# A change to a kernel

A Trainium2 kernel in raw Bass. Each change is traced through the code before it is run; then its result is given, and at the end why.

## The inputs

From the reference program:

~~~python
kernel_name = 'mk_vit_tower_d1_tok_img768_r4_dd4955'
~~~

The reference program's inputs, by name, type and shape:

~~~text
x: float32 [64, 3, 112, 112]
L0_tok_ln_gamma: float32 [3840]
L0_tok_ln_beta: float32 [3840]
L0_tok_W: float32 [3840, 192]
L0_tok_b: float32 [192]
L0_attn_w_attn: float32 [192, 576]
L0_attn_b_attn: float32 [576]
L0_attn_w_proj: float32 [192, 192]
L0_attn_b_proj: float32 [192]
L0_ffn_Ws: float32 [192, 8]
L0_ffn_bs: float32 [8]
L0_ffn_W1: float32 [8, 192, 768]
L0_ffn_b1: float32 [8, 768]
L0_ffn_W2: float32 [8, 768, 192]
L0_ffn_b2: float32 [8, 192]
~~~

## The kernel

This version passes the check below. Parts that the changes do not touch are left out, as marked.

~~~python
from collections import namedtuple
from contextlib import ExitStack
import concourse.bass as bass
from concourse import mybir
from concourse.alu_op_type import AluOpType as ALU
F32 = mybir.dt.float32
BF16 = mybir.dt.bfloat16
I32 = mybir.dt.int32
U32 = mybir.dt.uint32
ACT = mybir.ActivationFunctionType
AX = mybir.AxisListType.X
IMAGES, CH, SIDE, PATCH = 64, 3, 112, 16
GRID = SIDE // PATCH
SEQ = GRID * GRID
TOKENS = IMAGES * SEQ
DIM = 192
HALF = DIM // 2
HEADS, DH = 12, 16
GROUPS, HG = 2, 6
EXPERTS, FFN = 8, 768
SHIFTS = 5
PATCH_DIM = PATCH * PATCH * SHIFTS * CH
LN_EPS = 1e-5
PAIRS = IMAGES // 2
SLOT = 64
PAIR_TOKENS = 2 * SEQ
SPAN = SEQ + SLOT
BLOCKS = -(-TOKENS // 128)
LAST_ROWS = TOKENS - (BLOCKS - 1) * 128
CHUNKS = 8
MULTIPLICITIES = (5, 4, 3, 1)
TILE = 128
TILES = (TOKENS + EXPERTS * (TILE - 1)) // TILE
FT = FFN // 128
FH = FT // 2
ROW = 2 * DIM
VALUES = 5
INDEX, PROB = slice(0, 2), slice(2, 5)
EARLY = PAIRS - 4
SKIP = 8192
Step = namedtuple("Step", "n half par quad ring")
def window():
    pixels = []
    for r in range(-1, PATCH + 1):
        for q in range(-1, PATCH + 1):
            if 0 <= r < PATCH or 0 <= q < PATCH:
                m = sum(0 <= r + dr < PATCH and 0 <= q + dq < PATCH
                        for dr, dq in ((0, 0), (0, 1), (0, -1), (1, 0), (-1, 0)))
                pixels += [(m, r, q, c) for c in range(CH)]
    place, multiplicity, base = {}, [], 0
    for m in MULTIPLICITIES:
# ... lines 52 to 56 left out
        base += rows
    return place, multiplicity
WINDOW, MULTIPLICITY = window()
KROWS = len(MULTIPLICITY)
SHIFTED = sum(m > 1 for m in MULTIPLICITY)
LOAD_ROWS = 128
LOAD_SHIFTED = -(-SHIFTED // 16) * 16
_at = 0
def _columns(n):
    global _at
    _at += n
    return slice(_at - n, _at)
C_IDENT = _columns(128)
C_IOTA = _columns(128)
C_BEFORE = _columns(128)
C_HEADS = _columns(HG)
C_FIRST = _columns(EXPERTS)
C_PAIR = _columns(PAIRS)
C_MEAN = _columns(1)
C_VALID = _columns(1)
C_JUNK = _columns(1)
C_TOKEN = _columns(1)
C_PICK = _columns(1)
C_POWER = _columns(1)
C_EPS = _columns(1)
C_WIDTH = _at
def at_least(eng, sem, value):
    if not isinstance(value, int) or value > 0:
        eng.wait_ge(sem, value)
FIRST_BLOCK = Step(0, 0, 0, 0, 0)
def is_first(step):
    return isinstance(step.n, int) and step.n == 0
def fixed_steps(i, count):
    def at(k):
        n = i + k
        return Step(n, n // 2, n % 2, n // 4, n % 4) if 0 <= n < count else None
    return at
def moving_steps(j, u):
    def at(k):
        c = 5 + u + k
        return Step(j * 4 + c, j * 2 + c // 2, c % 2, j + c // 4, c % 4)
    return at
def blocks_loop(eng, body):
    trips = (BLOCKS - 8) // 4
    for i in range(-3, 5):
        body(fixed_steps(i, BLOCKS))
    with eng.Fori(0, trips) as j:
        for u in range(4):
            body(moving_steps(j, u))
    for i in range(5 + 4 * trips, BLOCKS - 1):
        body(fixed_steps(i, BLOCKS))
def pairs_loop(eng, body, block_body, blocks_first=False):
    for i in range(-1, 5):
        steps = [(body, fixed_steps(i, PAIRS))]
        if 0 <= i < 4:
            steps.insert(0 if blocks_first else 1, (block_body, fixed_steps(BLOCKS - 1 + i, BLOCKS)))
        for step, at in steps:
            step(at)
    with eng.Fori(0, (PAIRS - 8) // 4) as j:
        for u in range(4):
            body(moving_steps(j, u))
    for i in range(PAIRS - 3, PAIRS + 3):
        body(fixed_steps(i, PAIRS))
def tiles_loop(eng, body):
    for i in range(-2, 5):
        body(fixed_steps(i, TILES))
    with eng.Fori(0, (TILES - 8) // 4) as j:
        for u in range(4):
            body(moving_steps(j, u))
    for i in range(TILES - 3, TILES + 1):
        body(fixed_steps(i, TILES))
def build(nc, consts, xcol, wtok, gamma_beta, tok_b, wqkv, wproj, wrouter, w1, b1, w2, b2, out):
    assert PAIRS % 4 == 0 and TILES % 4 == 0
    with ExitStack() as ctx:
        def sb(name, shape, dt=F32):
            return ctx.enter_context(nc.sbuf_tensor(name, shape, dt))
        def bank(name):
            return ctx.enter_context(nc.psum_tensor(name, [128, 512], F32))
        def sem(name):
            return ctx.enter_context(nc.semaphore(name))
        h0_dram = nc.dram_tensor("token_h0", [TOKENS, DIM], F32, kind="Internal").ap()
        rows_dram = nc.dram_tensor("token_rows", [TOKENS, ROW], F32, kind="Internal").ap()
        out_rows = out.rearrange("b s d -> (b s) d")
        cst = sb("cst", [128, C_WIDTH])
        ident = cst[:, C_IDENT]
        gb = sb("gb", [KROWS, 2, CHUNKS, SHIFTS])
        gam, bet = gb[:, 0], gb[:, 1]
        tokb = sb("tokb", [1, DIM])
        ones = sb("ones", [128, 128])
        weff = sb("weff", [KROWS, CHUNKS, DIM + 1])
        c1 = sb("c1", [128, DIM])
        c0 = sb("c0", [128, DIM])
        wqkv_sb = sb("wqkv_sb", [HALF + 1, 2, 3 * DIM])
        wproj_sb = sb("wproj_sb", [HALF + 1, 2, DIM])
        wrouter_sb = sb("wrouter_sb", [HALF + 1, 2, EXPERTS])
        w2_sb = sb("w2_sb", [128, EXPERTS, FT, DIM])
        wt_in = w2_sb[:].rearrange("k e f d -> k (e f) d")[:, 0:CHUNKS * SHIFTS, :]\
# ... lines 154 to 185 left out
        logits = sb("logits", [128, PAIRS, EXPERTS])
        qk_ps, v_ps, s0_ps, s1_ps, pt0_ps, pt1_ps, o_ps, t3_ps = (
            bank(n) for n in ("qk_ps", "v_ps", "s0_ps", "s1_ps", "pt0_ps", "pt1_ps", "o_ps", "t3_ps"))
        s_ps, pt_ps = (s0_ps, s1_ps), (pt0_ps, pt1_ps)
        pj_ps = o_ps[:, 256:256 + DIM]
        lg_ps = t3_ps[:, 256:256 + EXPERTS]
        y_ps, t1_ps, c1_ps, c0_ps = (pt0_ps, pt1_ps, v_ps, o_ps), t3_ps, s0_ps, s1_ps
        r_mx = sb("r_mx", [128, PAIRS])
        r_sh = sb("r_sh", [128, PAIRS, EXPERTS])
# ... lines 195 to 240 left out
        g = [sb(f"g{i}", [128, ROW]) for i in range(4)]
        gT = sb("gT", [128, 2, 128])
        hT = [sb(f"hT{i}", [128, FT, TILE]) for i in range(2)]
        yb = sb("yb", [128, DIM])
        g_at = [sb(f"g_at{i}", [128, 1], U32) for i in range(4)]
        s_at = [sb(f"s_at{i}", [128, 1], U32) for i in range(2)]
        res = [sb(f"res{i}", [128, DIM]) for i in range(2)]
        consts_in, gb_in, wq_in, w2_in = sem("consts_in"), sem("gb_in"), sem("wq_in"), sem("w2_in")
        b1_in = sem("b1_in")
        wt_in_sem = [sem(f"wt_in{c}") for c in range(CHUNKS)]
# ... lines 251 to 281 left out
        g_in = [sem(f"g_in{i}") for i in range(4)]
        gt_mm, gT_done, up_mm, gelu_done, down_mm = (
            sem("gt_mm"), sem("gT_done"), sem("up_mm"), sem("gelu_done"), sem("down_mm"))
        yb_done, res_done = sem("yb_done"), sem("res_done")
        g_at_done, s_at_done = sem("g_at_done"), sem("s_at_done")
        res_out = [sem(f"res_out{i}") for i in range(2)]
        waited = [sem("waited_dve"), sem("waited_pool")]
        def apart(eng):
            eng.sem_inc(waited[0 if eng is nc.vector else 1], 1)
        def tile_values(eng, values, ready):
            for n in range(0, PAIRS, 8):
                for v in range(values.start, values.stop):
                    ins = eng.tensor_tensor(tile_v[:, n:n + 8, v, :], tile_oh[:, n:n + 8, :],
                                            vals[:, n:n + 8, v].unsqueeze(2).to_broadcast([128, 8, TILES]), ALU.mult)
                ins.then_inc(ready, 1)
        block = ctx.enter_context(nc.Block())
        @block.sync
        def _(sp):
            sp.dma_start(gb[:], gamma_beta).then_inc(gb_in, 16)
            for c in range(CHUNKS):
                sp.dma_start(wt_in[:, c, 0], wtok[:, c, 0]).then_inc(wt_in_sem[c], 16)
                sp.dma_start(wt_in[0:LOAD_SHIFTED, c, 1:], wtok[0:LOAD_SHIFTED, c, 1:]).then_inc(wt_in_sem[c], 16)
            def load_x(b):
                at_least(sp, tok_mm, b.n - 3)
                at_least(sp, sq_done, b.n - 3)
                src = xcol[bass.ds(b.n, 1)].rearrange("a k c t -> (a k) c t")
                sp.dma_start(x_in_mem[b.ring], src).then_inc(x_in[b.ring], 16)
            def store_embedding(b):
                sp.wait_ge(hb_done, b.n + 1)
                rows = LAST_ROWS if isinstance(b.n, int) and b.n == BLOCKS - 1 else 128
                sp.dma_start(h0_dram[bass.ds(b.n * 128, rows), :], hb[b.par][0:rows, :]).then_inc(hb_out[b.par], 16)
            def block_body(block):
                if b := block(3):
                    load_x(b)
                if b := block(-1):
                    store_embedding(b)
            blocks_loop(sp, block_body)
            def load_second_layer(p):
                if isinstance(p.n, int) and p.n == 0:
                    sp.wait_ge(c0_half_mm, 1)
                    sp.wait_ge(centred, CHUNKS)
                    sp.dma_start(b2_sb[:], b2.unsqueeze(0).to_broadcast([128, EXPERTS, DIM])).then_inc(w2_in, 16)
                    sp.dma_start(b1_sb[:], b1).then_inc(b1_in, 16)
                width = EXPERTS * FT * DIM // PAIRS
                part = bass.ds(p.n * width, width)
                sp.dma_start(w2_sb[:].rearrange("k e f d -> k (e f d)")[:, part],
                             w2.rearrange("k e f d -> k (e f d)")[:, part]).then_inc(w2_in, 16)
            def load_embedding(p):
                if isinstance(p.n, int) and p.n == 0:
                    for i in range(2):
                        sp.wait_ge(hb_out[i], 16 * ((BLOCKS + 1 - i) // 2))
                at_least(sp, h1_done, p.n - 3)
                for a in range(2):
                    sp.dma_start(h0[p.ring][a * SLOT:a * SLOT + SEQ, :],
                                 h0_dram[bass.ds(p.n * PAIR_TOKENS + a * SEQ, SEQ), :]).then_inc(h0_in[p.ring], 16)
            def store_rows(p):
                sp.wait_ge(xn2_done, p.n + 1)
                for a in range(2):
                    sp.dma_start(rows_dram[bass.ds(p.n * PAIR_TOKENS + a * SEQ, SEQ), :],
                                 row[p.par][a * SLOT:a * SLOT + SEQ, :]).then_inc(row_out[p.par], 16)
            def body(pair):
                if p := pair(-1):
                    load_embedding(p)
                if p := pair(0):
                    load_second_layer(p)
                if p := pair(-3):
                    store_rows(p)
            pairs_loop(sp, body, block_body, blocks_first=True)
            sp.wait_ge(eid_done, 1)
            def tile_body(tile):
                if t := tile(2):
                    at_least(sp, up_mm, 2 * (t.n - 1))
                    e = sp.value_load(eid[0:1, bass.ds(t.n, 1)], min_val=0, max_val=EXPERTS - 1)
                    sp.dma_start(w1s[t.par], w1[bass.ds(e, 1)].rearrange("e k f -> (e k) f"))\
                        .then_inc(w1_in[t.par], 16)
            tiles_loop(sp, tile_body)
            for i in range(2):
                sp.wait_ge(row_out[i], 32 * (PAIRS // 2))
                sp.wait_ge(res_out[i], 16 * (TILES // 2))
        @block.tensor
        def _(pe):
            def sum_beta(first):
                for s in range(SHIFTS):
                    for i in range(2):
                        c = first + i
                        if s == 0:
                            pe.wait_ge(wt_in_sem[c], 32)
                        rows = KROWS if s == 0 else SHIFTED
                        mm = pe.matmul(c0_ps[i * 64:(i + 1) * 64, 0:DIM],
                                       bet[0:rows, c, s:s + 1].to_broadcast([rows, 64]), wt_in[0:rows, c, s, :],
                                       start=(first == 0 and s == 0), stop=(first == CHUNKS - 2 and s == SHIFTS - 1))
                return mm
            pe.wait_ge(init_done, 1)
            pe.wait_ge(gb_in, 16)
            for c in range(CHUNKS):
                if c % 2 == 0 and c < CHUNKS - 2:
                    sum_beta(c)
                pe.wait_ge(weff_step, 2 * (SHIFTS - 1) * (c // 2 + 1) - 1 + c % 2)
# ... lines 380 to 383 left out
            def fold_beta():
                pe.wait_ge(c0_half_sb, 1)
                pe.wait_ge(consts_in, 32)
                pe.matmul(c0_ps[:, 256:256 + DIM], cst[:, C_PICK].to_broadcast([128, 128]), c0_half[:, :],
                          start=True, stop=False)
                pe.matmul(c0_ps[:, 256:256 + DIM], ones[0:1, :], tokb[:, :], start=False, stop=True).then_inc(c0_mm, 1)
            def tokens(b):
                pe.wait_ge(x_in[b.ring], 16 * (b.quad + 1))
                at_least(pe, hb_done, b.n - 3)
                y = y_ps[b.ring]
                for c in range(CHUNKS):
                    if isinstance(b.n, int) and b.n == 0:
                        pe.wait_ge(centred, c + 1)
                    pe.matmul(y[:, 0:DIM + 1], xt[b.ring][:, c, :], weff[:, c, :],
                              start=(c == 0), stop=(c == CHUNKS - 1))
                pe.wait_ge(sqr_done, b.n + 1)
                pe.matmul(y[:, DIM + 1:DIM + 2], sqr[b.par][:, :], cst[0:KROWS, C_MEAN],
                          start=True, stop=True).then_inc(tok_mm, 1)
            def turn(src, dst, n, ready, done):
                pe.wait_ge(ready, n + 1)
                for k in range(2):
                    mm = pe.transpose(dst[0:HALF, k * 128:(k + 1) * 128],
                                      src[:, k * HALF:(k + 1) * HALF], ident)
                mm.then_inc(done, 1)
            def block_body(block):
                if b := block(0):
                    tokens(b)
                    if isinstance(b.n, int) and b.n == 0:
                        fold_beta()
                if b := block(-3):
                    at_least(pe, xnT_done, b.n)
                    if isinstance(b.n, int) and b.n == BLOCKS - 1:
                        pe.wait_ge(lg_done, 1)
                    turn(xn[b.par], t1_ps, b.n, xn_done, t1_mm)
            blocks_loop(pe, block_body)
            def project_qk(p):
                pe.wait_ge(xp_done, p.n + 1)
                at_least(pe, qk_sb, p.n)
                for m in range(2 * GROUPS):
                    for k in range(2):
                        kr = HALF + 1 - k
                        mm = pe.matmul(qk_ps[0:HALF, m * PAIR_TOKENS:(m + 1) * PAIR_TOKENS],
                                       wqkv_sb[0:kr, k, m * HALF:(m + 1) * HALF], xp[p.par][0:kr, k, 0:PAIR_TOKENS],
                                       start=(k == 0), stop=(k == 1))
                mm.then_inc(qk_mm, 1)
            def project_v(p, a):
                if a == 0:
                    if isinstance(p.n, int) and p.n == 0:
                        pe.wait_ge(hb_done, BLOCKS - 2)
                    at_least(pe, v_sb, p.n)
                for odd in range(2):
                    w = slice(2 * DIM + odd * HALF, 2 * DIM + (odd + 1) * HALF)
                    for k in range(2):
                        kr = HALF + 1 - k
                        mm = pe.matmul(v_ps[odd * SLOT:(odd + 1) * SLOT, a * HALF:(a + 1) * HALF],
                                       xp[p.par][0:kr, k, a * SEQ:a * SEQ + SLOT], wqkv_sb[0:kr, k, w],
                                       start=(k == 0), stop=(k == 1))
                if a == 1:
                    mm.then_inc(v_mm, 1)
            def scores(p):
                pe.wait_ge(km_done, p.n + 1)
                for gr in range(GROUPS):
                    at_least(pe, ssub, 2 * p.n - 1 + gr)
                    for a in range(2):
                        mm = pe.matmul(s_ps[gr][a * SLOT:(a + 1) * SLOT, 0:HG * SEQ],
                                       qk[p.par][:, 2 * gr, a * SEQ:a * SEQ + SLOT],
                                       km[:, gr, a].rearrange("k h t -> k (h t)"), start=True, stop=True)
                    mm.then_inc(s_mm, 1)
            def turn_probs(p):
                for gr in range(GROUPS):
                    pe.wait_ge(p_done, 2 * p.n + 1 + gr)
                    at_least(pe, pt_sb, 2 * p.n - 1 + gr)
                    for i in range(HG // 2):
                        hp = gr * (HG // 2) + i
                        mm = pe.transpose(pt_ps[gr][:, i * 128:(i + 1) * 128],
                                          pr[:, 2 * hp:2 * hp + 2, :].rearrange("p h t -> p (h t)"), ident)
                    mm.then_inc(pt_mm, 1)
            def mix(p):
                pe.wait_ge(v_sb, p.n + 1)
                at_least(pe, h1_done, p.n)
                for hp in range(HG):
                    if hp % (HG // 2) == 0:
                        pe.wait_ge(pt_sb, 2 * p.n + 1 + hp // (HG // 2))
                    row0, half = hp % 3 * 2 * DH, hp // 3
                    for a in range(2):
                        at = half * 128 + a * SLOT
                        mm = pe.matmul(o_ps[row0:row0 + 2 * DH, at:at + SEQ], vb[p.ring][:, a, hp, :],
                                       prT[:, hp, a * SLOT:a * SLOT + SEQ], start=True, stop=True)
                mm.then_inc(pv_mm, 1)
            def project(p):
                pe.wait_ge(oT_done, p.n + 1)
                for k in range(2):
                    kr = HALF + 1 - k
                    mm = pe.matmul(pj_ps, oT[0:kr, k, :], wproj_sb[0:kr, k, :],
                                   start=(k == 0), stop=(k == 1))
                mm.then_inc(pj_mm, 1)
            def router(p):
                pe.wait_ge(x2T_done, p.n + 1)
                for k in range(2):
                    kr = HALF + 1 - k
                    mm = pe.matmul(lg_ps, x2T[0:kr, k, :], wrouter_sb[0:kr, k, :],
                                   start=(k == 0), stop=(k == 1))
                mm.then_inc(lg_mm, 1)
            def body(pair):
                if p := pair(0):
                    if isinstance(p.n, int) and p.n == 0:
                        pe.wait_ge(wq_in, 16 * 3)
                    project_qk(p)
                if p := pair(-1):
                    scores(p)
                if p := pair(-2):
                    if isinstance(p.n, int) and p.n == 0:
                        pe.wait_ge(hb_done, BLOCKS)
                    turn_probs(p)
                if p := pair(0):
                    project_v(p, 0)
                if p := pair(-2):
                    mix(p)
                if p := pair(-3):
                    if isinstance(p.n, int) and p.n < 2:
                        pe.wait_ge(xnT_done, BLOCKS - 1 + p.n)
                    at_least(pe, lg_done, p.n)
                    turn(row[p.par], t3_ps, p.n, xn2_done, t3_mm)
                if p := pair(0):
                    project_v(p, 1)
                if p := pair(-2):
                    project(p)
                if p := pair(-3):
                    router(p)
# ... lines 513 to 518 left out
            def place(values, dst, ready, done):
                for n in range(PAIRS):
                    if n % 8 == 0:
                        pe.wait_ge(slots_ready, n // 8 + 1)
                        pe.wait_ge(ready, n // 8 + 1)
                    mm = pe.matmul(dst[:, 0:TILES * (values.stop - values.start)], slot_oh[:, n, :],
                                   tile_v[:, n, values, :].rearrange("p v t -> p (v t)"),
                                   start=(n == 0), stop=(n == PAIRS - 1))
                mm.then_inc(done, 1)
# ... lines 528 to 531 left out
            def turn_rows(t):
                pe.wait_ge(g_in[t.ring], 16 * (t.quad + 1))
                at_least(pe, gT_done, t.n)
                pe.transpose(t3_ps[:, 0:128], g[t.ring][:, 0:128], ident)
                pe.transpose(t3_ps[0:DIM - 128, 128:256], g[t.ring][:, 128:DIM], ident).then_inc(gt_mm, 1)
            def up(t):
                pe.wait_ge(gT_done, t.n + 1)
                if isinstance(t.n, int) and t.n == 1:
                    pe.wait_ge(prob_read, 1)
                pe.wait_ge(w1_in[t.par], 16 * (t.half + 1))
                for hb in range(2):
                    at_least(pe, gelu_done, 2 * (t.n - 2) + 1 + hb)
                    for i in range(FH):
                        f = hb * FH + i
                        pe.matmul(h_ps[t.par][hb][:, i * TILE:(i + 1) * TILE], w1s[t.par][:, f * 128:(f + 1) * 128],
                                  gT[:, 0, :], start=(i == 0), stop=False, skip_group_check=True)
                for i in range(FH):
                    for hb in range(2):
                        r = slice(hb * 64, hb * 64 + 64)
                        mm = pe.matmul(h_ps[t.par][hb][:, i * TILE:(i + 1) * TILE],
                                       w1s[t.par][r, FFN + i * 128:FFN + (i + 1) * 128], gT[r, 1, :],
                                       start=False, stop=True, skip_group_check=True)
                        if i == FH - 1:
                            mm.then_inc(up_mm, 1)
            def down(t):
                e = pe.value_load(eid[0:1, bass.ds(t.n, 1)], min_val=0, max_val=EXPERTS - 1)
                at_least(pe, yb_done, t.n - 1)
                for f in range(FT):
                    if f % FH == 0:
                        pe.wait_ge(gelu_done, 2 * t.n + 1 + f // FH)
                    mm = pe.matmul(out_ps[t.par][:, 0:DIM], hT[t.par][:, f, :],
                                   w2_sb[:, bass.ds(e, 1), f, :].rearrange("p e d -> p (e d)"),
                                   start=(f == 0), stop=(f == FT - 1))
                mm.then_inc(down_mm, 1)
            def tile_body(tile):
                if t := tile(0):
                    up(t)
                    if isinstance(t.n, int) and t.n == 0:
                        place(PROB, v_ps, prob_ready, prob_placed)
                if t := tile(1):
                    turn_rows(t)
                if t := tile(-1):
                    down(t)
            pe.wait_ge(eid_done, 1)
            tiles_loop(pe, tile_body)
        @block.scalar
        def _(act):
            act.dma_start(tokb[:], tok_b.rearrange("(a d) -> a d", a=1)).then_inc(consts_in, 16)
            act.wait_ge(gb_in, 16)
            for c in range(CHUNKS):
                if c == 1:
                    act.dma_start(cst[:], consts).then_inc(consts_in, 16)
                act.wait_ge(wt_in_sem[c], 32)
                act.activation(weff[:, c, 0:DIM], wt_in[0:KROWS, c, 0, :], ACT.Copy, scale=gam[:, c, 0:1])\
                    .then_inc(weff_first, 1)
            def square(b):
                act.wait_ge(x_in[b.ring], 16 * (b.quad + 1))
                at_least(act, sqr_done, b.n - 1)
                act.activation(sq[b.par][:], xt[b.ring], ACT.Square).then_inc(sq_done, 1)
            square(FIRST_BLOCK)
            act.wait_ge(c0_half_mm, 1)
            act.copy(c0_half[:], c0_ps[:, 0:DIM]).then_inc(c0_half_sb, 1)
            act.dma_start(wqkv_sb[:], wqkv).then_inc(wq_in, 16)
            act.dma_start(wproj_sb[:], wproj).then_inc(wq_in, 16)
            act.dma_start(wrouter_sb[:], wrouter).then_inc(wq_in, 16)
            def copy_block(b):
                act.wait_ge(t1_mm, b.n + 1)
                act.copy(xnT[:, :, bass.ds(b.n * 128, 128)],
                         t1_ps[0:HALF, 0:256].rearrange("k (a t) -> k a t", a=2)).then_inc(xnT_done, 1)
            def copy_pair(p):
                act.wait_ge(xnT_done, min(BLOCKS, (p.n * PAIR_TOKENS + SPAN - 1) // 128 + 1)
                            if isinstance(p.n, int) else BLOCKS)
                at_least(act, v_mm, p.n - 1)
                act.copy(xp[p.par][0:HALF, :, :], xnT[:, :, bass.ds(p.n * PAIR_TOKENS, SPAN)]).then_inc(xp_done, 1)
            def copy_turned(dst, src, ready, used, n, done):
                act.wait_ge(ready, n + 1)
                at_least(act, used, n)
                act.copy(dst[0:HALF, :, :].rearrange("k a t -> k (a t)"), src[0:HALF, 0:256]).then_inc(done, 1)
            def exps(p, gr):
                act.wait_ge(ssub, 2 * p.n + 1 + gr)
                at_least(act, p_done, 2 * p.n - 1 + gr)
                act.activation(ex[:, gr], ss[:, gr], ACT.Exp, scale=float(DH) ** -0.5).then_inc(exp_done, 1)
            def copy_qk(p):
                act.wait_ge(qk_mm, p.n + 1)
                at_least(act, s_mm, 2 * p.n - 2)
                at_least(act, km_done, p.n - 1)
                act.copy(qk[p.par][:, :, 0:PAIR_TOKENS],
                         qk_ps[0:HALF, 0:4 * PAIR_TOKENS].rearrange("k (m t) -> k m t", m=4)).then_inc(qk_sb, 1)
            def copy_probs(p):
                at_least(act, pv_mm, p.n)
                for gr in range(GROUPS):
                    act.wait_ge(pt_mm, 2 * p.n + 1 + gr)
                    act.copy(prT[:, gr * 3:gr * 3 + 3, :].rearrange("p h s -> p (h s)"),
                             pt_ps[gr][:, 0:384]).then_inc(pt_sb, 1)
            def copy_mixed(p):
                act.wait_ge(pv_mm, p.n + 1)
                at_least(act, pj_mm, p.n)
                def tokens_of(x):
                    return x.rearrange("k (h a t) -> k h a t", h=2, a=2)[:, :, :, 0:SEQ]
                act.copy(tokens_of(oT[0:HALF, :, :].rearrange("k h t -> k (h t)")), tokens_of(o_ps[0:HALF, 0:256]))\
                    .then_inc(oT_done, 1)
            act.wait_ge(init_done, 1)
            def block_body(block):
                if (b := block(2)) and not is_first(b):
                    square(b)
                if b := block(-3):
                    copy_block(b)
            blocks_loop(act, block_body)
            def body(pair):
                if p := pair(0):
                    copy_qk(p)
                if p := pair(-2):
                    copy_probs(p)
                if p := pair(-1):
                    exps(p, 0)
                if p := pair(-2):
                    copy_mixed(p)
                if p := pair(-3):
                    copy_turned(x2T, t3_ps, t3_mm, lg_mm, p.n, x2T_done)
                if p := pair(-1):
                    exps(p, 1)
                if p := pair(1):
                    copy_pair(p)
            pairs_loop(act, body, block_body)
            act.wait_ge(r_exp, 2)
            act.activation(r_ex[:], r_sh[:], ACT.Exp).then_inc(r_exp, 1)
            def gelus(t):
                h_ps = ((s0_ps, s1_ps), (qk_ps, v_ps))
                e = act.value_load(eid[0:1, bass.ds(t.n, 1)], min_val=0, max_val=EXPERTS - 1)
                at_least(act, down_mm, t.n - 1)
                for hb in range(2):
                    act.wait_ge(up_mm, 2 * t.n + 1 + hb)
                    for i in range(FH):
                        f = hb * FH + i
                        ins = act.activation(hT[t.par][:, f, :], h_ps[t.par][hb][:, i * TILE:(i + 1) * TILE], ACT.Gelu,
                                             bias=b1_sb[:, bass.ds(e * FT + f, 1)])
                    ins.then_inc(gelu_done, 1)
            def copy_rows(t):
                act.wait_ge(gt_mm, t.n + 1)
                at_least(act, up_mm, 2 * t.n)
                act.copy(gT[:, 0, :], t3_ps[:, 0:128])
                for r in (slice(0, DIM - 128), slice(DIM - 128, 128)):
                    last = act.copy(gT[r, 1, :], t3_ps[0:DIM - 128, 128:256])
                last.then_inc(gT_done, 1)
            def tile_body(tile):
                if t := tile(0):
                    gelus(t)
                if t := tile(1):
                    copy_rows(t)
            act.wait_ge(eid_done, 1)
            act.wait_ge(b1_in, 16)
            tiles_loop(act, tile_body)
        @block.gpsimd
        def _(pool):
            for x in h0:
                x_zero = pool.memset(x[:], 0.0)
            x_zero.then_inc(h0_zero, 1)
            pool.wait_ge(init_done, 1)
            pool.wait_ge(consts_in, 32)
            def mask_k(p):
                pool.wait_ge(qk_sb, p.n + 1)
                at_least(pool, s_mm, 2 * p.n)
                heads = cst[0:HALF, C_HEADS].unsqueeze(2).to_broadcast([HALF, HG, SEQ])
                for gr in range(GROUPS):
                    for a in range(2):
                        k = qk[p.par][:, 2 * gr + 1, a * SEQ:(a + 1) * SEQ].unsqueeze(1).to_broadcast([HALF, HG, SEQ])
                        last = pool.tensor_tensor(km[:, gr, a], k, heads, ALU.mult)
                last.then_inc(km_done, 1)
            def divide(p):
                for gr in range(GROUPS):
                    pool.wait_ge(rden_done, 2 * p.n + 1 + gr)
                    at_least(pool, pt_mm, 2 * p.n - 1 + gr)
                    pool.tensor_tensor(pr[:, gr * HG:(gr + 1) * HG, 0:SEQ], ex[:, gr],
                                       rden[:, gr].unsqueeze(2).to_broadcast([128, HG, SEQ]), ALU.mult)\
                        .then_inc(p_done, 1)
            def inverse_deviation(mv, ve, rs, n, ready, ve_sem, done):
                pool.wait_ge(ready, n + 1)
                pool.tensor_tensor(ve[:], mv[:, 1:2], cst[:, C_EPS], ALU.add).then_inc(ve_sem, 1)
                pool.wait_ge(ve_sem, n + 1)
                pool.tensor_tensor(rs[:], ve[:], cst[:, C_POWER], ALU.pow).then_inc(done, 1)
            def token_deviation(p):
                pool.wait_ge(st_done, p.n + 1)
                pool.tensor_tensor(tok_m2[:], tok_st[:, 0:1], tok_st[:, 0:1], ALU.mult).then_inc(m2_done, 1)
                pool.wait_ge(m2_done, p.n + 1)
                pool.tensor_tensor(tok_var[:], tok_st[:, 1:2], tok_m2[:], ALU.subtract).then_inc(var_done, 1)
                pool.wait_ge(var_done, p.n + 1)
                pool.tensor_tensor(tok_rs[:], tok_var[:], cst[:, C_POWER], ALU.pow).then_inc(tok_rstd, 1)
            def block_body(block):
                if b := block(-1):
                    token_deviation(b)
                    inverse_deviation(mv1, ve1, rs1, b.n, mv1_done, ve1_done, rs1_done)
            blocks_loop(pool, block_body)
            def body(pair):
                if p := pair(-3):
                    inverse_deviation(mv2, ve2, rs2, p.n, mv2_done, ve2_done, rs2_done)
                if p := pair(0):
                    mask_k(p)
                if p := pair(-1):
                    divide(p)
# ... lines 731 to 736 left out
            def gather(t):
                at_least(pool, res_done, t.n - 3)
                apart(pool)
                pool.tensor_copy(g_at[t.ring][:], gather_at[:, bass.ds(t.n, 1)]).then_inc(g_at_done, 1)
                pool.wait_ge(g_at_done, t.n + 1)
                apart(pool)
                pool.indirect_dma_start(g[t.ring][:, :], None, rows_dram[:, :],
                                        bass.IndirectOffsetOnAxis(ap=g_at[t.ring][:, 0:1], axis=0))\
                    .then_inc(g_in[t.ring], 16)
            def scatter(t):
                pool.wait_ge(res_done, t.n + 1)
                at_least(pool, res_out[t.par], t.half * 16)
                apart(pool)
                pool.tensor_copy(s_at[t.par][:], scatter_at[:, bass.ds(t.n, 1)]).then_inc(s_at_done, 1)
                pool.wait_ge(s_at_done, t.n + 1)
                apart(pool)
                pool.indirect_dma_start(out_rows, bass.IndirectOffsetOnAxis(ap=s_at[t.par][:, 0:1], axis=0),
                                        res[t.par][:, :], None, bounds_check=TOKENS - 1, oob_is_err=False)\
                    .then_inc(res_out[t.par], 16)
            def tile_body(tile):
                if t := tile(3):
                    gather(t)
                if t := tile(-1):
                    scatter(t)
            gather(Step(0, 0, 0, 0, 0))
            tiles_loop(pool, tile_body)
        @block.vector
        def _(dve):
            dve.memset(ones[:], 1.0)
# ... lines 766 to 773 left out
            for v in vb:
                dve.memset(v[0:SLOT, :, :, DH:2 * DH], 0.0)
                last = dve.memset(v[SLOT:128, :, :, 0:DH], 0.0)
            last.then_inc(init_done, 1)
            dve.wait_ge(gb_in, 16)
            step = 0
# ... lines 780 to 793 left out
            def sum_squares(b):
                dve.wait_ge(sq_done, b.n + 1)
                at_least(dve, tok_mm, b.n - 1)
                dve.tensor_reduce(sqr[b.par][:, :], sq[b.par][:].rearrange("k c t -> k t c"), AX, ALU.add).then_inc(sqr_done, 1)
# ... lines 798 to 804 left out
            def shift_scores(p, gr):
                dve.wait_ge(s_mm, 2 * p.n + 1 + gr)
                v = s_ps[gr][:, 0:HG * SEQ].rearrange("p (h t) -> p h t", h=HG)
                dve.tensor_reduce(smx[:, gr], v, AX, ALU.max).then_inc(smax, 1)
                dve.wait_ge(smax, 2 * p.n + 1 + gr)
                at_least(dve, exp_done, 2 * p.n - 1 + gr)
                dve.tensor_tensor(ss[:, gr], v, smx[:, gr].unsqueeze(2).to_broadcast([128, HG, SEQ]),
                                  ALU.subtract).then_inc(ssub, 1)
            def sum_exps(p, gr):
                dve.wait_ge(exp_done, 2 * p.n + 1 + gr)
                dve.tensor_reduce(den[:, gr], ex[:, gr], AX, ALU.add).then_inc(den_done, 1)
                dve.wait_ge(den_done, 2 * p.n + 1 + gr)
                at_least(dve, p_done, 2 * p.n - 1 + gr)
                dve.reciprocal(rden[:, gr], den[:, gr]).then_inc(rden_done, 1)
            def copy_logits(p):
                dve.wait_ge(lg_mm, p.n + 1)
                dve.tensor_copy(logits[:, bass.ds(p.n, 1), :].rearrange("p a e -> p (a e)"),
                                lg_ps).then_inc(lg_done, 1)
            def copy_v(p):
                dve.wait_ge(v_mm, p.n + 1)
                at_least(dve, pv_mm, p.n - 3)
                v = v_ps[:, 0:DIM].rearrange("p (a h d) -> p a h d", a=2, h=HG)
                dve.tensor_copy(vb[p.ring][0:SLOT, :, :, 0:DH], v[0:SLOT])
                dve.tensor_copy(vb[p.ring][SLOT:128, :, :, DH:2 * DH], v[SLOT:128])\
                    .then_inc(v_sb, 1)
            def statistics(p, src, bn, mv, src_done, bn_sem, mv_sem):
                dve.wait_ge(src_done, p.n + 1)
                dve.bn_stats(bn[:], src).then_inc(bn_sem, 1)
                dve.wait_ge(bn_sem, p.n + 1)
                apart(dve)
                dve.bn_aggr(mv[:], bn[:]).then_inc(mv_sem, 1)
            def add_residual(p):
                dve.wait_ge(pj_mm, p.n + 1)
                dve.wait_ge(h0_in[p.ring], 32 * (p.quad + 1))
                at_least(dve, row_out[p.par], p.half * 32)
                at_least(dve, t3_mm, p.n - 1)
                dve.tensor_tensor(row[p.par][:, DIM:ROW], pj_ps, h0[p.ring][:], ALU.add).then_inc(h1_done, 1)
                statistics(p, row[p.par][:, DIM:ROW], bn2, mv2, h1_done, bn2_done, mv2_done)
            def second_norm(p):
                dve.wait_ge(mv2_done, p.n + 1)
                dve.wait_ge(rs2_done, p.n + 1)
                dve.tensor_scalar(row[p.par][:, 0:DIM], row[p.par][:, DIM:ROW], mv2[:, 0:1], rs2[:, 0:1],
                                  ALU.subtract, ALU.mult).then_inc(xn2_done, 1)
            def token_statistics(b):
                dve.wait_ge(tok_mm, b.n + 1)
                y = y_ps[b.ring]
                dve.tensor_copy(tok_st[:, 0:1], y[:, DIM:DIM + 1])
                dve.tensor_scalar(tok_st[:, 1:2], y[:, DIM + 1:DIM + 2], LN_EPS, None, ALU.add).then_inc(st_done, 1)
            def embed(b):
                if isinstance(b.n, int) and b.n == 0:
                    dve.wait_ge(c0_mm, 1)
                    dve.tensor_copy(c0[:], c0_ps[:, 256:256 + DIM]).then_inc(c0_sb, 1)
                    dve.wait_ge(c0_sb, 1)
                dve.wait_ge(tok_rstd, b.n + 1)
                at_least(dve, hb_out[b.par], b.half * 16)
                dve.scalar_tensor_tensor(out=hb[b.par][:], in0=y_ps[b.ring][:, 0:DIM], scalar=tok_rs[:, 0:1], in1=c0[:],
                                         op0=ALU.mult, op1=ALU.add).then_inc(hb_done, 1)
                statistics(b, hb[b.par][:], bn1, mv1, hb_done, bn1_done, mv1_done)
            def first_norm(b):
                dve.wait_ge(mv1_done, b.n + 1)
                at_least(dve, t1_mm, b.n - 1)
                dve.wait_ge(rs1_done, b.n + 1)
                dve.tensor_scalar(xn[b.par][:], hb[b.par][:], mv1[:, 0:1], rs1[:, 0:1],
                                  ALU.subtract, ALU.mult).then_inc(xn_done, 1)
            def block_body(block):
                if b := block(-1):
                    token_statistics(b)
                if (b := block(1)) and not is_first(b):
                    sum_squares(b)
                if b := block(-2):
                    first_norm(b)
                if b := block(-1):
                    embed(b)
            blocks_loop(dve, block_body)
# ... lines 879 to 883 left out
            def issue(ins):
                done[0] += 1
                ins.then_inc(r_step, 1)
            def need(step):
                dve.wait_ge(r_step, step)
            def step_(ins):
                issue(ins)
                need(done[0])
            def first_choices(n0, n1):
                pairs = slice(n0, n1)
                def over(x):
                    return x.unsqueeze(2).to_broadcast([128, n1 - n0, EXPERTS])
                dve.wait_ge(lg_done, n1)
                step_(dve.tensor_reduce(r_mx[:, pairs], logits[:, pairs], AX, ALU.max))
                dve.tensor_tensor(r_sh[:, pairs], logits[:, pairs], over(r_mx[:, pairs]), ALU.subtract).then_inc(r_exp, 1)
                step_(dve.tensor_tensor(r_eq[:, pairs], logits[:, pairs], over(r_mx[:, pairs]), ALU.is_equal))
                step_(dve.tensor_tensor(r_w[:, pairs], r_eq[:, pairs],
                                        cst[:, C_FIRST].unsqueeze(1).to_broadcast([128, n1 - n0, EXPERTS]), ALU.mult))
                step_(dve.tensor_reduce(r_wm[:, pairs], r_w[:, pairs], AX, ALU.max))
                dve.tensor_tensor(r_ohb[:, pairs], r_w[:, pairs], over(r_wm[:, pairs]), ALU.is_equal).then_inc(r_counts, 1)
            def body(pair):
                if p := pair(-3):
                    add_residual(p)
                if p := pair(-1):
                    shift_scores(p, 0)
                if p := pair(-3):
                    second_norm(p)
                    if isinstance(p.n, int) and p.n == PAIRS - 2:
                        first_choices(0, EARLY)
                if p := pair(-1):
                    shift_scores(p, 1)
                    sum_exps(p, 0)
                if p := pair(0):
                    copy_v(p)
                if p := pair(-1):
                    sum_exps(p, 1)
                if p := pair(-3):
                    copy_logits(p)
# ... lines 922 to 938 left out
            issue(dve.tensor_tensor(r_start[:], r_end[:], r_nt[:], ALU.subtract))
            issue(dve.tensor_tensor(r_ends[:], r_end[:].unsqueeze(1).to_broadcast([128, TILES, EXPERTS]),
                                    cst[:, C_IOTA][:, 0:TILES].unsqueeze(2).to_broadcast([128, TILES, EXPERTS]),
                                    ALU.is_le))
            need(done[0] - 1)
# ... lines 944 to 947 left out
            need(done[0] - 1)
            issue(dve.tensor_tensor(r_off2[:], r_off[:], r_base[:].unsqueeze(1).to_broadcast([128, PAIRS, EXPERTS]),
                                    ALU.add))
            need(done[0] - 1)
# ... lines 952 to 959 left out
            step_(dve.scalar_tensor_tensor(out=r_div[:], in0=r_divi[:], scalar=1.0,
                                           in1=cst[:, C_JUNK].to_broadcast([128, PAIRS]),
                                           op0=ALU.mult, op1=ALU.add))
            dve.tensor_tensor(tile_oh[:], r_div[:].unsqueeze(2).to_broadcast([128, PAIRS, TILES]),
                              iota_b[:, 0:TILES].unsqueeze(1).to_broadcast([128, PAIRS, TILES]), ALU.is_equal)\
                .then_inc(places_done, 1)
            for n in range(0, PAIRS, 8):
                dve.tensor_tensor(slot_oh[:, n:n + 8, :], r_mod[:, n:n + 8].unsqueeze(2).to_broadcast([128, 8, 128]),
                                  iota_b[:].unsqueeze(1).to_broadcast([128, 8, 128]), ALU.is_equal).then_inc(slots_ready, 1)
            dve.wait_ge(index_placed, 1)
            step_(dve.tensor_copy(got[:, INDEX], o_ps[:, 0:2 * TILES].rearrange("p (v t) -> p v t", v=2)))
            dve.tensor_scalar(g_empty[:], got[:, 0], 0.0, float(SKIP), ALU.is_equal, ALU.mult)
            step_(dve.scalar_tensor_tensor(out=g_idx[:], in0=got[:, 1], scalar=float(PAIR_TOKENS), in1=got[:, 0],
                                           op0=ALU.mult, op1=ALU.add))
            dve.tensor_scalar(gather_at[:], g_idx[:], -1.0, 0.0, ALU.add, ALU.max)
            dve.scalar_tensor_tensor(out=scatter_at[:], in0=g_idx[:], scalar=-1.0, in1=g_empty[:],
                                     op0=ALU.add, op1=ALU.add).then_inc(idx_done, 1)
            dve.wait_ge(r_exp, 3)
            step_(dve.tensor_reduce(r_den[:], r_ex[:], AX, ALU.add))
            step_(dve.reciprocal(r_prob[:], r_den[:]))
            step_(dve.tensor_copy(vals[:, :, 2], r_prob[:]))
            step_(dve.tensor_tensor(r_res[:], r_prob[:], vals[:, :, 2], ALU.subtract))
            step_(dve.tensor_copy(vals[:, :, 3], r_res[:]))
            step_(dve.tensor_tensor(r_res2[:], r_res[:], vals[:, :, 3], ALU.subtract))
            step_(dve.tensor_copy(vals[:, :, 4], r_res2[:]))
            tile_values(dve, PROB, prob_ready)
            dve.wait_ge(prob_placed, 1)
            dve.tensor_copy(got[:, PROB], v_ps[:, 0:3 * TILES].rearrange("p (v t) -> p v t", v=3)).then_inc(prob_read, 1)
            dve.wait_ge(prob_read, 1)
            step_(dve.tensor_tensor(g_p12[:], got[:, 2], got[:, 3], ALU.add))
            step_(dve.tensor_tensor(prob[:], g_p12[:], got[:, 4], ALU.add))
            out_ps = (pt0_ps, pt1_ps)
            dve.wait_ge(w2_in, 16 * (PAIRS + 1))
            def tile_body(tile):
                if t := tile(-1):
                    e = dve.value_load(eid[0:1, bass.ds(t.n, 1)], min_val=0, max_val=EXPERTS - 1)
                    dve.wait_ge(down_mm, t.n + 1)
                    at_least(dve, res_done, t.n)
                    dve.tensor_tensor(yb[:], out_ps[t.par][:, 0:DIM],
                                      b2_sb[:, bass.ds(e, 1), :].rearrange("p e d -> p (e d)"), ALU.add).then_inc(yb_done, 1)
                    dve.wait_ge(yb_done, t.n + 1)
                    at_least(dve, res_out[t.par], t.half * 16)
                    dve.scalar_tensor_tensor(out=res[t.par][:], in0=yb[:], scalar=prob[:, bass.ds(t.n, 1)],
                                             in1=g[t.ring][:, DIM:ROW], op0=ALU.mult, op1=ALU.add).then_inc(res_done, 1)
            tiles_loop(dve, tile_body)
def constants():
    import numpy as np
    c = np.zeros((128, C_WIDTH), np.float32)
    p = np.arange(128)
    c[:, C_IDENT] = np.eye(128)
    c[:, C_IOTA] = p[None, :]
    c[:, C_BEFORE] = np.where((p[:, None] >= p[None, :]) & (p % SLOT < SEQ)[:, None], -1, 0)
    c[:, C_HEADS] = p[:, None] // DH == np.arange(HG)[None, :]
    c[:, C_FIRST] = EXPERTS - np.arange(EXPERTS)[None, :]
    c[:, C_PAIR] = np.arange(PAIRS)[None, :]
    c[:KROWS, C_MEAN] = np.asarray(MULTIPLICITY, np.float64)[:, None] / PATCH_DIM
    c[:, C_VALID] = (p % SLOT < SEQ)[:, None]
    c[:, C_JUNK] = (p % SLOT >= SEQ)[:, None] * 64.0
# ... lines 1018 to 1020 left out
    c[:, C_EPS] = LN_EPS
    return c
def lay_out(inputs):
    import numpy as np
    a = {k: np.asarray(v) for k, v in inputs.items()}
    x = a["x"]
    f32 = x.dtype
    padded = np.zeros((IMAGES, CH, SIDE + 2, SIDE + 2), f32)
    padded[:, :, 1:-1, 1:-1] = x
    tokens = np.zeros((LOAD_ROWS, CHUNKS, BLOCKS * 128), f32)
    for (r, q, c), (chunk, k) in WINDOW.items():
        v = padded[:, c, r + 1:r + 1 + SIDE:PATCH, q + 1:q + 1 + SIDE:PATCH]
        tokens[k, chunk, :TOKENS] = v[:, :GRID, :GRID].reshape(-1)
    xcol = tokens.reshape(LOAD_ROWS, CHUNKS, BLOCKS, 128).transpose(2, 0, 1, 3)
    moves = ((0, 0), (0, -1), (0, 1), (-1, 0), (1, 0))
    w = a["L0_tok_W"].reshape(PATCH, PATCH, SHIFTS, CH, DIM)
    gb = np.stack([a[n].reshape(PATCH, PATCH, SHIFTS, CH) for n in ("L0_tok_ln_gamma", "L0_tok_ln_beta")])
    wtok = np.zeros((LOAD_ROWS, CHUNKS, SHIFTS, DIM), f32)
    gamma_beta = np.zeros((KROWS, 2, CHUNKS, SHIFTS), f32)
    for (r, q, c), (chunk, k) in WINDOW.items():
        at = 0
        for s, (dr, dq) in enumerate(moves):
            ph, pw = r - dr, q - dq
            if 0 <= ph < PATCH and 0 <= pw < PATCH:
                wtok[k, chunk, at] = w[ph, pw, s, c]
                gamma_beta[k, :, chunk, at] = gb[:, ph, pw, s, c]
                at += 1
    def halves(weight, bias):
        m = np.zeros((HALF + 1, 2, weight.shape[1]), f32)
        m[:HALF] = weight.reshape(2, HALF, -1).transpose(1, 0, 2)
        m[HALF, 0] = bias
        return m
    def qkv_order(m):
        q, k, v = m[..., :DIM], m[..., DIM:2 * DIM], m[..., 2 * DIM:]
        v = v.reshape(v.shape[:-1] + (HG, 2, DH)).swapaxes(-3, -2).reshape(v.shape)
        return np.concatenate([q[..., :HALF], k[..., :HALF], q[..., HALF:], k[..., HALF:], v], axis=-1)
    w1 = a["L0_ffn_W1"]
    return {
        "consts": constants(),
        "xcol": xcol,
        "wtok": wtok,
        "gamma_beta": gamma_beta,
        "tok_b": a["L0_tok_b"],
        "wqkv": halves(qkv_order(a["L0_attn_w_attn"]), qkv_order(a["L0_attn_b_attn"])),
        "wproj": halves(a["L0_attn_w_proj"], a["L0_attn_b_proj"]),
        "wrouter": halves(a["L0_ffn_Ws"], a["L0_ffn_bs"]),
        "w1": np.concatenate([w1[:, 0:128], np.concatenate([w1[:, 128:, 0:FFN // 2], w1[:, 128:, FFN // 2:]], axis=1)], axis=2),
        "b1": np.ascontiguousarray(a["L0_ffn_b1"].reshape(EXPERTS * FT, 128).T),
        "w2": np.ascontiguousarray(a["L0_ffn_W2"].reshape(EXPERTS, FT, 128, DIM).transpose(2, 0, 1, 3)),
        "b2": a["L0_ffn_b2"],
    }
def kernel(**inputs):
    import numpy as np
    import concourse.bacc as bacc
    from concourse.bass_utils import run_bass_kernel_spmd
    nc = bacc.Bacc("TRN2", target_bir_lowering=False, num_devices=1)
    arrays = {k: np.ascontiguousarray(v) for k, v in lay_out(inputs).items()}
    args = [nc.dram_tensor(k, v.shape, mybir.dt.from_np(v.dtype), kind="ExternalInput").ap()
            for k, v in arrays.items()]
    out = nc.dram_tensor("out", (IMAGES, SEQ, DIM), F32, kind="ExternalOutput").ap()
    build(nc, *args, out)
    r = run_bass_kernel_spmd(nc, [arrays], core_ids=[0])
    return r.results[0]["out"]
~~~

## The check

Each version is built for the chip and then run in the instruction-level simulator with its race detector on. The run must end, and the outputs must be finite and agree with the reference within bounds. A version can fail by a data race, a semaphore race, a deadlock, NaN or inf, wrong values, a read of memory that it has not written, or a refusal by the build. The simulator fills memory that was never written with NaN and refuses most reads of bytes that still belong to an earlier tile.

## Change 1, to the kernel above

~~~diff
--- before.py
+++ after.py
@@ -125,7 +125,7 @@
             body(moving_steps(j, u))
     for i in range(TILES - 3, TILES + 1):
         body(fixed_steps(i, TILES))
-def build(nc, consts, xcol, wtok, gamma_beta, tok_b, wqkv, wproj, wrouter, w1, b1, w2, b2, out):
+def build(nc, consts, xcol, wtok, gamma_beta, tok_b, wqkv, bqkv, wproj, bproj, wrouter, brouter, w1, b1, w2, b2, out):
     assert PAIRS % 4 == 0 and TILES % 4 == 0
     with ExitStack() as ctx:
         def sb(name, shape, dt=F32):
@@ -310,9 +310,15 @@
                 sp.wait_ge(hb_done, b.n + 1)
                 rows = LAST_ROWS if isinstance(b.n, int) and b.n == BLOCKS - 1 else 128
                 sp.dma_start(h0_dram[bass.ds(b.n * 128, rows), :], hb[b.par][0:rows, :]).then_inc(hb_out[b.par], 16)
+            def load_first_layer():
+                for tile, weight, bias in ((wqkv_sb, wqkv, bqkv), (wproj_sb, wproj, bproj), (wrouter_sb, wrouter, brouter)):
+                    sp.dma_start(tile[0:HALF], weight).then_inc(wq_in, 16)
+                    sp.dma_start(tile[HALF:HALF + 1, 0, :], bias.unsqueeze(0)).then_inc(wq_in, 16)
             def block_body(block):
                 if b := block(3):
                     load_x(b)
+                if (b := block(0)) and is_first(b):
+                    load_first_layer()
                 if b := block(-1):
                     store_embedding(b)
             blocks_loop(sp, block_body)
@@ -487,7 +493,7 @@
             def body(pair):
                 if p := pair(0):
                     if isinstance(p.n, int) and p.n == 0:
-                        pe.wait_ge(wq_in, 16 * 3)
+                        pe.wait_ge(wq_in, 16 * 6)
                     project_qk(p)
                 if p := pair(-1):
                     scores(p)
@@ -591,9 +597,6 @@
             square(FIRST_BLOCK)
             act.wait_ge(c0_half_mm, 1)
             act.copy(c0_half[:], c0_ps[:, 0:DIM]).then_inc(c0_half_sb, 1)
-            act.dma_start(wqkv_sb[:], wqkv).then_inc(wq_in, 16)
-            act.dma_start(wproj_sb[:], wproj).then_inc(wq_in, 16)
-            act.dma_start(wrouter_sb[:], wrouter).then_inc(wq_in, 16)
             def copy_block(b):
                 act.wait_ge(t1_mm, b.n + 1)
                 act.copy(xnT[:, :, bass.ds(b.n * 128, 128)],
@@ -666,18 +669,9 @@
                         ins = act.activation(hT[t.par][:, f, :], h_ps[t.par][hb][:, i * TILE:(i + 1) * TILE], ACT.Gelu,
                                              bias=b1_sb[:, bass.ds(e * FT + f, 1)])
                     ins.then_inc(gelu_done, 1)
-            def copy_rows(t):
-                act.wait_ge(gt_mm, t.n + 1)
-                at_least(act, up_mm, 2 * t.n)
-                act.copy(gT[:, 0, :], t3_ps[:, 0:128])
-                for r in (slice(0, DIM - 128), slice(DIM - 128, 128)):
-                    last = act.copy(gT[r, 1, :], t3_ps[0:DIM - 128, 128:256])
-                last.then_inc(gT_done, 1)
             def tile_body(tile):
                 if t := tile(0):
                     gelus(t)
-                if t := tile(1):
-                    copy_rows(t)
             act.wait_ge(eid_done, 1)
             act.wait_ge(b1_in, 16)
             tiles_loop(act, tile_body)
@@ -983,6 +977,14 @@
             step_(dve.tensor_tensor(r_res2[:], r_res[:], vals[:, :, 3], ALU.subtract))
             step_(dve.tensor_copy(vals[:, :, 4], r_res2[:]))
             tile_values(dve, PROB, prob_ready)
+            def copy_rows(t):
+                dve.wait_ge(gt_mm, t.n + 1)
+                at_least(dve, up_mm, 2 * t.n)
+                dve.tensor_copy(gT[:, 0, :], t3_ps[:, 0:128])
+                for r in (slice(0, DIM - 128), slice(DIM - 128, 128)):
+                    last = dve.tensor_copy(gT[r, 1, :], t3_ps[0:DIM - 128, 128:256])
+                last.then_inc(gT_done, 1)
+            copy_rows(FIRST_BLOCK)
             dve.wait_ge(prob_placed, 1)
             dve.tensor_copy(got[:, PROB], v_ps[:, 0:3 * TILES].rearrange("p (v t) -> p v t", v=3)).then_inc(prob_read, 1)
             dve.wait_ge(prob_read, 1)
@@ -991,6 +993,8 @@
             out_ps = (pt0_ps, pt1_ps)
             dve.wait_ge(w2_in, 16 * (PAIRS + 1))
             def tile_body(tile):
+                if (t := tile(1)) and not is_first(t):
+                    copy_rows(t)
                 if t := tile(-1):
                     e = dve.value_load(eid[0:1, bass.ds(t.n, 1)], min_val=0, max_val=EXPERTS - 1)
                     dve.wait_ge(down_mm, t.n + 1)
@@ -1045,11 +1049,8 @@
                 wtok[k, chunk, at] = w[ph, pw, s, c]
                 gamma_beta[k, :, chunk, at] = gb[:, ph, pw, s, c]
                 at += 1
-    def halves(weight, bias):
-        m = np.zeros((HALF + 1, 2, weight.shape[1]), f32)
-        m[:HALF] = weight.reshape(2, HALF, -1).transpose(1, 0, 2)
-        m[HALF, 0] = bias
-        return m
+    def halves(weight):
+        return np.ascontiguousarray(weight.reshape(2, HALF, -1).transpose(1, 0, 2))
     def qkv_order(m):
         q, k, v = m[..., :DIM], m[..., DIM:2 * DIM], m[..., 2 * DIM:]
         v = v.reshape(v.shape[:-1] + (HG, 2, DH)).swapaxes(-3, -2).reshape(v.shape)
@@ -1061,9 +1062,12 @@
         "wtok": wtok,
         "gamma_beta": gamma_beta,
         "tok_b": a["L0_tok_b"],
-        "wqkv": halves(qkv_order(a["L0_attn_w_attn"]), qkv_order(a["L0_attn_b_attn"])),
-        "wproj": halves(a["L0_attn_w_proj"], a["L0_attn_b_proj"]),
-        "wrouter": halves(a["L0_ffn_Ws"], a["L0_ffn_bs"]),
+        "wqkv": halves(qkv_order(a["L0_attn_w_attn"])),
+        "bqkv": qkv_order(a["L0_attn_b_attn"]),
+        "wproj": halves(a["L0_attn_w_proj"]),
+        "bproj": a["L0_attn_b_proj"],
+        "wrouter": halves(a["L0_ffn_Ws"]),
+        "brouter": a["L0_ffn_bs"],
         "w1": np.concatenate([w1[:, 0:128], np.concatenate([w1[:, 128:, 0:FFN // 2], w1[:, 128:, FFN // 2:]], axis=1)], axis=2),
         "b1": np.ascontiguousarray(a["L0_ffn_b1"].reshape(EXPERTS * FT, 128).T),
         "w2": np.ascontiguousarray(a["L0_ffn_W2"].reshape(EXPERTS, FT, 128, DIM).transpose(2, 0, 1, 3)),
~~~

### Trace

1. Hunks in order.
 - `build` signature: adds `bqkv`, `bproj`, `brouter`.
 - SP: `load_first_layer` issues six DMAs into `wqkv_sb`, `wproj_sb`, `wrouter_sb`, each adding 16 to `wq_in`, at block step 0.
 - PE: the `wq_in` wait goes from 48 to 96.
 - ACT: three weight DMAs go, and so does `copy_rows` (reads `t3_ps`, writes `gT`, increments `gT_done`).
 - DVE: `copy_rows(FIRST_BLOCK)` before the `prob_placed` wait, then `copy_rows` at `tile(1)` for n≥1.
 - Host: `halves` loses the bias row, and three bias arrays are added.

2. Do the arguments line up? `kernel` builds `args` in dictionary order: consts, xcol, wtok, gamma_beta, tok_b, wqkv, bqkv, wproj, bproj, wrouter, brouter, w1, b1, w2, b2. The signature has the same order.

3. Shapes of the new DMAs. `halves` gives [96, 2, N], and `tile[0:HALF]` is [96, 2, N] for N = 576, 192, 8. The bias has shape [N]; `unsqueeze(0)` makes [1, N], against `tile[96:97, 0, :]`, also [1, N]. All are fp32, so no cast is asked of an SP DMA. The destinations are disjoint: partitions 0 to 95, and partition 96.

4. Is anything left unwritten that is read? The old host array also wrote row 96 of half 1 as zero; now nobody writes `tile[96, 1, :]`. Readers use `kr = HALF + 1 - k`: k=0 reads 97 rows of half 0, k=1 reads 96 rows of half 1. `project_qk`, `project_v`, `project` and `router` all do this. Row 96 of half 1 is never read.

5. Completion. Six DMAs at 16 each give 96, and the only printed wait is `pe.wait_ge(wq_in, 16 * 6)` at pair 0, before the first `project_qk`. The Trainium skill's DMA page warns that partial counts on a shared semaphore prove nothing, and that a small DMA may finish before a large one. The wait asks for the whole total, so no subset can meet it. PE takes it once, ahead of all uses of the three tensors.

6. Earlier start. On ACT these DMAs followed `act.wait_ge(c0_half_mm, 1)`. On SP the order is `load_x(0)`, `load_x(1)`, `load_x(2)`, `load_x(3)`, then `load_first_layer`; `at_least` with 3-3=0 waits on nothing. So the weights may land during the weff phase. `wqkv_sb`, `wproj_sb`, `wrouter_sb` are separate `sb(...)` allocations; the printed alias `wt_in` is laid over `w2_sb` only. Lines 154 to 185 are left out, so another view there cannot be inspected; no printed line places one over these tensors. SP then proceeds to `load_x(4)` on `tok_mm` 1; no new wait was added to SP.

7. `copy_rows` on DVE, operand legality. VectorE may read PSUM; fp32 in and out. `gT[64:128, 1, :]` takes `t3_ps[0:64, 128:256]`: one input, 64 partitions, output starting at 64. The two-SBUF-input quadrant hang needs two SBUF tensor inputs; there are none here. An fp32 copy keeps the values.

8. Does `copy_rows(0)` deadlock before `prob_placed`? It waits `gt_mm >= 1`; `up_mm` at 0 is skipped. PE at i=-1 runs `turn_rows(0)`, needing `g_in[0]` = 16 from `gather(0)`. Could hidden pool lines before `gather(0)` need something DVE does later? Before the change, `prob_placed` already came from `place(PROB)`, which stands after `up(0)`, after `gT_done` 1, after `turn_rows(0)`, after `gather(0)`. DVE waited for `prob_placed` at this same spot, so everything `gather(0)` needs was already upstream of it. `tile_values(dve, PROB, prob_ready)` precedes `copy_rows(0)`, so `place(PROB)` is fed as well. That closes it.

9. First trips. DVE copies rows 0, `gT_done`=1; PE `up(0)`, `up_mm`=2, `place(PROB)`, then `turn_rows(1)` (`gT_done`≥1), `gt_mm`=2. DVE passes `prob_placed`, increments `prob_read`, waits `w2_in` 528, which SP issued in the pairs loop. DVE i=-1: `tile(1)` is n=0, skipped by `is_first`. DVE i=0: `copy_rows(1)` needs `gt_mm` 2 and `up_mm` 2, both due; `gT_done`=2. PE i=1: `up(1)` needs `gT_done` 2 and `prob_read` 1, then `turn_rows(2)`, then `down(0)`. DVE i=1: `copy_rows(2)` needs `gt_mm` 3, `up_mm` 4, both ahead of `down(0)` on PE; then it waits `down_mm` 1.

10. Middle trip i=10. PE `up(10)` needs `gT_done` 11 (DVE trip 9, first item) and `gelu_done` 17 and 18 (gelus(8)). `turn_rows(11)` needs `g_in` of `gather(11)`, which needs `res_done` 8, tile 7, DVE trip 8. DVE `copy_rows(11)` needs `gt_mm` 12 and `up_mm` 22, both before `down(9)` on PE. `down(9)` needs `yb_done` 8, tile 7, DVE trip 8. No cycle. ACT `gelus(10)` needs only `up_mm` 21/22 and `down_mm` 9, so its lost copies block nothing.

11. Last trips. At i=TILES-2 `copy_rows(TILES-1)` is issued; at TILES-1 and TILES `tile(1)` is None. The count is one plus TILES-1 = TILES, matching the turns. The moving loop runs i from 5 to TILES-4 with n from 6, non-integer, so `is_first` is false.

12. Races on `gT` and `t3_ps`. Overwriting `gT` for n waits `up_mm` 2n: both increments of `up(n-1)` fired, and the skill says matmuls complete in program order. `turn_rows(n)` overwrites `t3_ps` after `gT_done` n. `gT_done` is on the third DVE copy; does that cover the first two? The skill describes the Vector queue as strict FIFO, each next op starting after the pipe drains unless it is not held; and `copy_v` signals two copies by its last in the same way. The three copies do not read each other, and PE acts on the last completion. No same-bank access overlaps.

13. Removed ACT waits. ACT's `gt_mm` and `up_mm` 2n waits protected only `gT`. `hT` is guarded by `down_mm` n-1 and the h banks by `up_mm`; `v_ps` for tile 1 still by `prob_read`. `r_step` counts are untouched, since `copy_rows` does not call `issue`.

14. Weighing: no printed line yields a fault. The riskiest new access is DVE's `gT` write under PE's reads, closed by `at_least(dve, up_mm, 2 * t.n)`; next is the early weight load, closed by separate allocations and the wait for 96, apart from the unseen lines. The forecast is that it passes.

Verdict before the run: it passes the check (chance of passing: 86 in 100).

### Result

The version passed the check. It also gave the right result on a Trainium2 chip.

## Why change 1 passed

A near version deadlocked:

~~~text
DeadlockException: Deadlock detected!
simulate(): machine quiescent with 8 timeline(s) still parked — deadlock:
  Core 0: DVE waits for PE, PE waits for DVE.
  The program has branches, so an instruction said to be still to come may never run.
  Core 0: DVE is stuck at I-5767 (TensorCopy, kernel.py:981): prob_placed (Sem188) is 0 and must be >= 1. PE I-1866 (Matmult, kernel.py:530) would add 1, but comes 48 instructions after I-1814, where PE is stuck.
[cut]
~~~

From that version to this one:

~~~diff
--- before.py
+++ after.py
@@ -978,4 +978,12 @@
             step_(dve.tensor_copy(vals[:, :, 4], r_res2[:]))
             tile_values(dve, PROB, prob_ready)
+            def copy_rows(t):
+                dve.wait_ge(gt_mm, t.n + 1)
+                at_least(dve, up_mm, 2 * t.n)
+                dve.tensor_copy(gT[:, 0, :], t3_ps[:, 0:128])
+                for r in (slice(0, DIM - 128), slice(DIM - 128, 128)):
+                    last = dve.tensor_copy(gT[r, 1, :], t3_ps[0:DIM - 128, 128:256])
+                last.then_inc(gT_done, 1)
+            copy_rows(FIRST_BLOCK)
             dve.wait_ge(prob_placed, 1)
             dve.tensor_copy(got[:, PROB], v_ps[:, 0:3 * TILES].rearrange("p (v t) -> p v t", v=3)).then_inc(prob_read, 1)
@@ -985,13 +993,6 @@
             out_ps = (pt0_ps, pt1_ps)
             dve.wait_ge(w2_in, 16 * (PAIRS + 1))
-            def copy_rows(t):
-                dve.wait_ge(gt_mm, t.n + 1)
-                at_least(dve, up_mm, 2 * t.n)
-                dve.tensor_copy(gT[:, 0, :], t3_ps[:, 0:128])
-                for r in (slice(0, DIM - 128), slice(DIM - 128, 128)):
-                    last = dve.tensor_copy(gT[r, 1, :], t3_ps[0:DIM - 128, 128:256])
-                last.then_inc(gT_done, 1)
             def tile_body(tile):
-                if t := tile(1):
+                if (t := tile(1)) and not is_first(t):
                     copy_rows(t)
                 if t := tile(-1):
~~~

The change moves `copy_rows` from ACT to DVE, and DVE has a blocking wait between the router work and its tile loop. PE runs `turn_rows(0)`, then `up(0)`, which begins with `pe.wait_ge(gT_done, t.n + 1)`, and only then `place(PROB, v_ps, prob_ready, prob_placed)`. So `prob_placed` depends on `gT_done` reaching 1, which DVE must now supply before its own `dve.wait_ge(prob_placed, 1)`. The line that does so is `copy_rows(FIRST_BLOCK)`, standing just before that wait. It needs only `gt_mm` 1, from `turn_rows(0)`; `tile_values(dve, PROB, prob_ready)` has already been issued, so `place` is fed too. `not is_first(t)` then keeps tile 0 from being copied twice.

The near version defined `copy_rows` after that wait and called it first from `tile_body`. Its message shows DVE stuck at the TensorCopy that needs `prob_placed`, value 0, with PE's Matmult I-1866 to come 48 instructions after I-1814, where PE is stuck. The message does not name PE's semaphore; `gT_done` in `up(0)` is likely, and the code order gives exactly that cycle. The rule comes from the code: each engine's stream runs its waits in order, so a producer placed behind a wait that depends on it never runs.

The trace in hindsight. The forecast was right. Step 8 decided it: it followed `prob_placed` back through `up(0)`, `gT_done` and `turn_rows(0)` and saw that `copy_rows(0)` stands before the wait. The near version's deadlock bears out that chain.

Step 13 is false in "protected only `gT`". `act.wait_ge(gt_mm, t.n + 1)` ordered the read of `t3_ps` after the transposes; the `up_mm` wait guarded `gT`. Both moved to DVE with the copies, so the conclusion stands.

Step 6 left a doubt over the omitted allocation lines; the simulator pass shows no race or wrong value from the earlier weight loads. Step 8 did not need the omitted pool lines, because the old `prob_placed` wait already implied `gather(0)`.

To carry over. When a producer moves to another engine, list the blocking waits already in that engine's stream and check that the first production comes before any wait whose own producer depends on it, as `gT_done` before `prob_placed` here.
